# A change to a kernel

A Trainium2 kernel in raw Bass. Each change is traced through the code before it is run; then its result is given, and at the end why.

## The inputs

From the reference program:

~~~python
kernel_name = 'mk_decoder_preln_d1_seqx_r8_5b6403'
~~~

The reference program's inputs, by name, type and shape:

~~~text
x: float32 [32, 128, 128]
ctx_1024: float32 [32, 77, 128]
L0_attn_Wq: float32 [128, 128]
L0_attn_bq: float32 [128]
L0_attn_Wk: float32 [128, 128]
L0_attn_bk: float32 [128]
L0_attn_Wv: float32 [128, 128]
L0_attn_bv: float32 [128]
L0_attn_Wp: float32 [128, 128]
L0_attn_bp: float32 [128]
L0_xattn_Wq: float32 [128, 128]
L0_xattn_bq: float32 [128]
L0_xattn_Wk: float32 [128, 128]
L0_xattn_bk: float32 [128]
L0_xattn_Wv: float32 [128, 128]
L0_xattn_bv: float32 [128]
L0_xattn_Wo: float32 [128, 128]
L0_xattn_bo: float32 [128]
L0_ffn_Wg: float32 [128, 8]
L0_ffn_bg: float32 [8]
L0_ffn_W1: float32 [8, 128, 512]
L0_ffn_b1: float32 [8, 512]
L0_ffn_W2: float32 [8, 512, 128]
L0_ffn_b2: float32 [8, 128]
L0_ffn_gamma: float32 [128]
L0_ffn_beta: float32 [128]
~~~

## The kernel

This version passes the check below. Parts that the changes do not touch are left out, as marked.

~~~python
import concourse.bass as bass
from concourse import mybir
from contextlib import ExitStack
F32 = mybir.dt.float32
F16 = mybir.dt.float16
BF16 = mybir.dt.bfloat16
I32 = mybir.dt.int32
U32 = mybir.dt.uint32
ALU = mybir.AluOpType
ACT = mybir.ActivationFunctionType
AX = mybir.AxisListType
P = 128
SEQS, L, D, LC = 32, 128, 128, 77
H, HD = 16, 8
GS = 4
NG = SEQS // GS
TOK = GS * L
CTOK = GS * LC
NJ, NB = 4, 4
VW = 32
VG = 16
SCALE = 1.0 / 8.0 ** 0.5
EPS = 1e-5
E, HID = 8, 512
NTOK = SEQS * L
TOPK = 2
HC = HID // P
REGION = NTOK + P
ROUND = 8
NT = -(-((NTOK * TOPK) // P + E - 1) // ROUND) * ROUND
# ... lines 31 to 39 stand in the diff
class Step:
    def __init__(self, at, slot, cross):
        self.at, self.slot, self.cross = at, slot, cross
        self.seq = slot - LAG if cross else slot
        self.group, self.i = self.seq // GS, self.seq % GS
        self.keys = LC if cross else L
def steps_of():
    out = []
    for slot in range(SLOTS):
# ... lines 49 to 53 left out
STEPS = steps_of()
NS = len(STEPS)
SELF_STEP = {st.seq: st.at for st in STEPS if not st.cross}
CROSS_STEP = {st.seq: st.at for st in STEPS if st.cross}
def plan():
    items, jobs = {}, {}
    def put(step, turn, name, g):
        items.setdefault((step, turn), []).append((name, g))
    def job(step, what, g):
        jobs.setdefault((step, what), []).append(g)
    for g in range(NG):
# ... lines 65 to 107 stand in the diff
    return ITEMS.get((st.at, j), [])
def jobs_at(step, what):
    return JOBS.get((step, what), [])
FIRST_ITEMS = [(name, g) for g in range(2) for name in ("xnt", "q", "rq", "k", "rk", "v")]
STEP_ITEMS = [it for st in STEPS for j in range(NJ) for it in items_at(st, j)]
TAIL_ITEMS = [(name, NG - 1) for name in ("x3t", "log", "pos")]
ITEM_NO = {it: n for n, it in enumerate(FIRST_ITEMS + STEP_ITEMS + TAIL_ITEMS)}
def item(name, g):
    n = ITEM_NO[(name, g)]
    return n % 2, n // 2 + 1
def decoder_layer(nc, x, ctx_t, w_self, b_self, bp, w_cross, b_cross, bo, wg, bg, w1, b1, w2, b2,
# ... lines 119 to 121 left out
    with stack:
        def sb(name, shape, dt=F32):
            return stack.enter_context(nc.sbuf_tensor(name, shape, dt))
        def pb(name, shape, dt=F32):
            return stack.enter_context(nc.psum_tensor(name, shape, dt))
        def sem(name):
            return stack.enter_context(nc.semaphore(name))
        x_rows = x.rearrange("(g i) l d -> l g i d", i=GS)
        out_rows = out.rearrange("s l d -> l s d")
        routed = nc.dram_tensor("routed", (SPARE + P, PAYW), F32, kind="Internal").ap()
        expert_out = nc.dram_tensor("expert_out", (YROWS + P, D), F32, kind="Internal").ap()
        def parts_in_dram(name, width):
            return nc.dram_tensor(name, (2, P, width), F16, kind="Internal").ap()
        q_parts, k_parts = parts_in_dram("q_parts", TOK), parts_in_dram("k_parts", TOK)
        q2_parts, k2_parts = parts_in_dram("q2_parts", TOK), parts_in_dram("k2_parts", CTOK)
# ... lines 137 to 146 left out
        onesr = sb("onesr", [P, NB, P], BF16)
        idf = sb("idf", [P, P])
# ... lines 149 to 156 stand in the diff
        ebaser, iota8 = etab[:, 0, :], etab[:, 1, :]
# ... lines 158 to 171 stand in the diff
        rpart = sb("rpart", [P, 2, 2, TOK], F16)
        qs = sb("qs", [P, 2, NB, TOK], F16)
        ks = sb("ks", [P, 2, NB, TOK], F16)
        va = sb("va", [P, 2, GS * H * VW + VG])
# ... lines 176 to 184 stand in the diff
        rs2 = sb("rs2", [P, 1])
        xn2 = sb("xn2", [P, 2 * GS, D])
        x2t = sb("x2t", [P, TOK])
        q2part = sb("q2part", [P, 2, TOK], F16)
        q2s = sb("q2s", [P, 2, NB, TOK], F16)
# ... lines 190 to 193 left out
        rden = sb("rden", [P, H])
# ... lines 195 to 202 stand in the diff
        lg = sb("lg", [P, GS, E])
        top = sb("top", [P, GS, 8])
        topi = sb("topi", [P, GS, 8], U32)
        topf = sb("topf", [P, GS, TOPK])
        hot = sb("hot", [P, GS, TOPK, E])
        hotb = sb("hotb", [P, GS, E], BF16)
        gap = sb("gap", [P, GS])
        gexp = sb("gexp", [P, GS])
        gden = sb("gden", [P, GS])
        minus1 = sb("minus1", [P, GS])
        seen = sb("seen", [P, E])
        seenb = sb("seenb", [P, E], BF16)
        gsum = sb("gsum", [P, 2, E])
        slot = sb("slot", [P, GS, E])
        picked = sb("picked", [P, GS, TOPK, E])
        destf = sb("destf", [P, GS, TOPK])
        dest = sb("dest", [P, GS, TOPK], I32)
# ... lines 220 to 253 left out
        S = [pb(f"S{i}", [P, 512]) for i in range(2)]
        ST = [pb(f"ST{i}", [P, 512]) for i in range(2)]
        AV = pb("AV", [P, 512])
        SM = pb("SM", [P, 512])
        W = [pb(f"W{i}", [P, 512]) for i in range(2)]
        SUM = (S[0], S[1], ST[0], ST[1])
        SUMS = AV[:, 0:2 * L]
        PROJ, MAXT, TURNED, ROWS = SM[:, 0:D], SM[:, 0:64].bitcast(BF16), SM[:, 0:2 * L], SM[:, 0:L]
        s_ready = sem("s_ready")
        s_first = sem("s_first")
# ... lines 264 to 275 stand in the diff
        s_nmt = sem("s_nmt")
# ... lines 277 to 280 left out
        s_proj = sem("s_proj")
        s_res = sem("s_res")
# ... lines 283 to 290 left out
        s_raw1 = sem("s_raw1")
# ... lines 292 to 303 left out
        s_xn1 = sem("s_xn1")
        s_parts = sem("s_parts")
        s_x1 = sem("s_x1")
        s_xn2 = sem("s_xn2")
        s_gap = sem("s_gap")
        s_gexp = sem("s_gexp")
        s_keep = [sem(f"s_keep{i}") for i in range(2)]
# ... lines 311 to 321 stand in the diff
        s_out = sem("s_out")
        s_park = {name: sem(f"s_park_{name}") for name in ("q", "k", "q2", "k2")}
        s_rep = {name: sem(f"s_rep_{name}") for name in ("q", "k", "q2", "k2")}
        WARM = 16
# ... lines 326 to 329 left out
        def scat_count(g):
            return 16 * (GS * TOPK * (g + 1) + 1)
# ... lines 332 to 378 left out
        CONSTS = (
            (idb[:, :], ident_bf), (wraw2, w_cross[:, 0:2, :]), (wcross[:, :, :], w_cross[:, 2:4, :]),
            (bcross[:, :], b_cross), (bprow, bp.partition_broadcast(P)), (borow, bo.partition_broadcast(P)),
        ) + tuple((bqk2[32 * b:32 * b + 32, :], by_row(b_cross, 3, b)) for b in range(NB)) + tuple(
            (onesr[32 * j:32 * j + 32, :, :], ones_rows[32 * j:32 * j + 32, j, :, :]) for j in range(NJ))
        LATER = (
            (upperb[:, :], upper), (etab[:, :, :], ebase), (wgs[:, :], wg), (rowid[:, :, :], row_id),
            (bgrow[:, :], bg.partition_broadcast(P)), (b1s[:, :], b1),
# ... lines 387 to 393 stand in the diff
            sp.dma_start(xin[:, 0, :, :], x_rows[:, 0, :, :]).then_inc(s_x[0], 16)
            for dst, src in FIRST:
                sp.dma_start(dst, src).then_inc(s_first, 16)
# ... lines 397 to 410 stand in the diff
                sp.dma_start(ctxb[:, :], ctx_t[:, g * CTOK:(g + 1) * CTOK]).then_inc(s_ctx, 16)
# ... lines 412 to 414 left out
            def spread(name, dram, rows, g, first, last):
                sp.wait_ge(s_park[name], 16 * (g + 1))
                if g >= 2:
                    for k in range(2):
                        sp.wait_ge(s_st[k], NJ // 2 * (last[(g - 2) * GS + GS - 1] + 1))
                for c in range(4):
                    h = c // 2 if first else c % 2
                    sp.dma_start(rows[c::4, :, :], dram[h].rearrange("(b i) n -> i b n", b=NB)).then_inc(s_rep[name], 16)
            def park_q(g):
                sp.wait_ge(s_parts, 2 * g + 1)
                park("q", q_parts, rpart[:, 0, :, :], g)
            def park_k(g):
                sp.wait_ge(s_parts, 2 * g + 2)
                park("k", k_parts, rpart[:, 1, :, :], g)
            def spread_q(g):
# ... lines 430 to 442 stand in the diff
                at = slice(g * GS * D, (g + 1) * GS * D)
                sp.dma_start(xn3all[:, at].rearrange("p (i d) -> p i d", d=D), pay[:, g % 2, :, 0, 0:D]).then_inc(s_keep[g % 2], 16)
            for g in range(2):
                park_q(g)
                park_k(g)
                spread_q(g)
                spread_k(g)
# ... lines 450 to 476 stand in the diff
                    weights(n - 20)
            sp.wait_ge(s_scat, 16)
            sp.dma_start(routed[SPARE:SPARE + P, :], filler[:, :]).then_inc(s_fill, 16)
            sp.wait_ge(s_cnti, 1)
            for e in range(E):
                c = sp.value_load(countsi[0:1, e:e + 1], min_val=0, max_val=NTOK)
                sp.dma_start(routed[bass.ds(c + e * REGION, P), :], filler[:, :]).then_inc(s_fill, 16)
            sp.wait_ge(s_fill, 16 * (E + 1))
            sp.wait_ge(s_scat, scat_count(NG - 1))
            sp.wait_ge(s_tab, 1)
            def load(m, c):
                row = sp.value_load(tab[0:1, 1, bass.ds(m * ROUND + c, 1)], min_val=0, max_val=SPARE)
                sp.dma_start(xr[:, c, :], routed[bass.ds(row, P), :]).then_inc(s_xr[c], 16)
# ... lines 490 to 510 left out
        def _(pe):
            mm = nc.tensor.matmul
# ... lines 513 to 515 left out
            def heads_of(st, j, b):
                rows = slice(32 * j, 32 * j + 32)
# ... lines 518 to 524 left out
            def score(st, p, b):
                q, k = heads_of(st, row_tile(p), b)
                ins = mm(S[p % 2][:, b * st.keys:(b + 1) * st.keys], q, k, start=True, stop=True)
# ... lines 528 to 536 left out
            def shifted(st, m, beside):
# ... lines 538 to 544 left out
                def part(j, b):
                    rows = slice(32 * j, 32 * j + 32)
                    return rows, ST[j % 2][0:st.keys, b * L:(b + 1) * L]
                pair = (2 * m, 2 * m + 1)
                for b in range(NB):
                    for j in pair:
                        rows, o = part(j, b)
# ... lines 552 to 554 left out
                    for j in pair:
                        rows, o = part(j, b)
                        q, k = heads_of(st, j, b)
                        ins = mm(o, k, q, start=False, stop=True)
# ... lines 559 to 562 left out
            def values(st, m):
# ... lines 564 to 577 left out
            def maxima_turned(st):
                pe.wait_ge(s_max, NJ * st.at + NJ)
                if st.at >= 3:
                    pe.wait_ge(s_res, st.at - 2)
                tr(MAXT, nmp[:, st.at % 2, :, :].rearrange("p j c -> p (j c)"), idb[:, :]).then_inc(s_maxt, 1)
            def sums_turned(st):
# ... lines 584 to 586 left out
                else:
                    pe.wait_ge(s_res, st.at)
# ... lines 589 to 593 left out
                tr(ROWS, onorm[:, :, :].rearrange("p h c -> p (h c)"), idf[:, :]).then_inc(s_rows, 1)
# ... lines 595 to 601 stand in the diff
                if c > 1:
                    pe.wait_ge(s_wf[bank], c - 1)
                if name == "xnt":
                    pe.wait_ge(s_xn1, g * GS + GS)
                    for i in range(GS):
                        last = tr(w[:, i * L:(i + 1) * L], xn1[:, i, :], idf[:, :])
# ... lines 608 to 655 left out
            def dense(n, bank):
                some = onesr[:, :, :].rearrange("p b c -> p (b c)")
                for _ in range(n):
                    mm(bank, idb[:, :], some[:, 0:bank.shape[1]], start=True, stop=True)
# ... lines 660 to 685 left out
            pe.wait_ge(s_bvb, 2)
# ... lines 687 to 694 stand in the diff
                if st.at == 0:
# ... lines 696 to 699 left out
            values(STEPS[-1], 1)
# ... lines 701 to 758 left out
        def _(act):
# ... lines 760 to 776 left out
            def rows_out(st):
                act.wait_ge(s_rows, st.at + 1)
                if st.at:
                    act.wait_ge(s_proj, st.at)
                move(onormt[:, :], ROWS, s_onormt)
            def high_part(g, k):
                act.wait_ge(s_sum, 2 * g + k + 1)
                if g:
                    act.wait_ge(s_park["q" if k == 0 else "k"], 16 * g)
                act.activation(rpart[:, k, 0, :], ra[:, k, :], ACT.Copy).then_inc(s_rhi, 1)
            def work(name, g):
                bank, c = item(name, g)
# ... lines 789 to 791 left out
                act.wait_ge(s_w[bank], c)
                if name == "xnt":
                    move(xnt[:, :], w[:, :], s_wf[bank])
                elif name == "v":
                    move(va[:, g % 2, VG:].rearrange("p (n c) -> p n c", c=VW)[:, :, 0:HD],
                         w[:, :].rearrange("p (n c) -> p n c", c=HD), s_wf[bank])
                elif name == "k2":
                    if g:
                        act.wait_ge(s_park["k2"], 16 * g)
# ... lines 801 to 807 stand in the diff
                    move(x2t[:, :], w[:, :], s_wf[bank])
                elif name == "q2":
                    if g:
                        act.wait_ge(s_park["q2"], 16 * g)
                    act.activation(q2part[:, 0, :], w[:, :], ACT.Identity, bias=bqk2[:, 0:1]).then_inc(s_q2hi, 1)
                elif name == "x3t":
                    move(xn3t[:, :], w[:, :], s_wf[bank])
                    act.activation(pay[:, g % 2, :, 1, 0:D], pay[:, g % 2, :, 0, 0:D], ACT.Copy).then_inc(s_copy, 1)
            def gate(g):
                act.wait_ge(s_gap, g + 1)
                act.activation(gexp[:, :], gap[:, :], ACT.Exp).then_inc(s_gexp, 1)
            def step(st):
# ... lines 820 to 826 left out
                if after:
# ... lines 828 to 843 stand in the diff
            act.wait_ge(s_first, 16 * len(FIRST))
# ... lines 845 to 847 left out
            for name, g in FIRST_ITEMS:
                if name == "v":
                    act.wait_ge(s_set, SET_STEPS)
# ... lines 851 to 888 left out
        def _(dve):
            V = nc.vector
            dve.wait_ge(s_ready, 1)
            def bias_rows():
                dve.wait_ge(s_const, 16 * len(CONSTS))
# ... lines 894 to 912 stand in the diff
                if p == 0 and st.at >= 2:
                    dve.wait_ge(s_maxt, st.at - 1)
                V.tensor_reduce(nmp[:, st.at % 2, row_tile(p), 0:NB], S[p % 2][:, 0:NB * st.keys].rearrange("p (b k) -> p b k", b=NB),
                                AX.X, ALU.max, negate=True).then_inc(s_max, 1)
            def norm_rows(st):
# ... lines 918 to 920 left out
                o = TURNED.rearrange("p (h c) -> p h c", c=VG)
                V.reciprocal(rden[:, :], o[:, :, HD:HD + 1].rearrange("p h c -> p (h c)")).then_inc(s_rden, 1)
                dve.wait_ge(s_rden, st.at + 1)
# ... lines 924 to 940 stand in the diff
                dve.wait_ge(s_res, n + 1)
                V.bn_stats(st2[:, n % 2, :], row_of(st)).then_inc(s_raw2, 1)
# ... lines 943 to 945 left out
                V.bn_aggr(mv2[:, n % 2, :], st2[:, n % 2, :]).then_inc(s_x1, 1)
            def work(name, g):
                bank, c = item(name, g)
                w = W[bank]
                w3 = w[:, :].rearrange("p (i l) -> p i l", i=GS)
                if name in ("q", "rq", "k", "rk"):
                    n = ("q", "rq", "k", "rk").index(name)
                    table, to = (sinb, rb) if n % 2 else (cosb, ra)
                    dve.wait_ge(s_w[bank], c)
                    if n % 2 == 0 and g:
                        dve.wait_ge(s_parts, 2 * (g - 1) + n // 2 + 1)
                    V.scalar_tensor_tensor(
                        to[:, n // 2, :].rearrange("p (i l) -> p i l", i=GS), w3, bqk[:, n:n + 1],
                        table[:, :].unsqueeze(1).to_broadcast([P, GS, L]), ALU.add, ALU.mult).then_inc(s_wf[bank], 1)
# ... lines 960 to 976 left out
            def routed_step(g, n, ins, alone=False, wait=True):
                ins.then_inc(s_route, 1)
                if wait and alone:
                    dve.wait_ge(s_route, g * CHOOSE + n)
                elif wait:
                    dve.wait_ge(s_route, g * CHOOSE + n)
            def choose(g, w, bank, c):
                dve.wait_ge(s_w[bank], c)
                V.tensor_tensor(lg[:, :, :], w[:, 0:GS * E].rearrange("p (i e) -> p i e", e=E),
                                bgrow[:, :].unsqueeze(1).to_broadcast([P, GS, E]), ALU.add).then_inc(s_wf[bank], 1)
                dve.wait_ge(s_wf[bank], c)
# ... lines 988 to 991 left out
            def mark(g):
                n = 2 * GS
                dve.wait_ge(s_route, g * CHOOSE + n)
                routed_step(g, n + 1, V.tensor_copy(topf[:, :, :], topi[:, :, 0:TOPK]))
                routed_step(g, n + 2, V.tensor_tensor(
                    hot[:, :, :, :], iota8.unsqueeze(1).unsqueeze(1).to_broadcast([P, GS, TOPK, E]),
# ... lines 998 to 1026 stand in the diff
                    maxima(after, 0)
                    maxima(after, 1)
                if last:
                    residual(last)
                for g in jobs_at(st.at, "mark"):
# ... lines 1032 to 1054 left out
            for name, g in FIRST_ITEMS:
                if (name, g) == ("xnt", 1):
                    statistics(1)
                    normed_group(1)
# ... lines 1059 to 1064 stand in the diff
            for st in STEPS:
                step(st)
# ... lines 1067 to 1070 left out
            residual_statistics(STEPS[-1])
            for name, g in TAIL_ITEMS:
# ... lines 1073 to 1079 stand in the diff
                ins.then_inc(s_tabs, 1)
                nt += 1
                dve.wait_ge(s_tabs, nt)
# ... lines 1083 to 1147 left out
            def chunk_out(n):
# ... lines 1149 to 1156 left out
                V.tensor_tensor(x2all[:, at], xn3all[:, at], x2all[:, at], ALU.add).then_inc(s_fin, 1)
# ... lines 1158 to 1163 left out
        def _(pool):
# ... lines 1165 to 1167 left out
            def set_up():
                G.memset(va[:, :, :], 0.0).then_inc(s_set, 1)
# ... lines 1170 to 1199 stand in the diff
                    pool.wait_ge(s_wf[bank], c)
                G.tensor_tensor(ra[:, k, :], ra[:, k, :], rb[:, k, :], ALU.add).then_inc(s_sum, 1)
            def low_part(g, k):
                pool.wait_ge(s_rhi, 2 * g + k + 1)
                G.tensor_tensor(rpart[:, k, 1, :], ra[:, k, :], rpart[:, k, 0, :], ALU.subtract).then_inc(s_parts, 1)
            def norm_instance(st):
                n = st.at
                mean, var = mv2[:, n % 2, 0:1], mv2[:, n % 2, 1:2]
                pool.wait_ge(s_x1, n + 1)
                G.tensor_scalar(ve2[:, :], var, EPS, None, ALU.add).then_inc(s_nrm2, 1)
                pool.wait_ge(s_nrm2, 2 * n + 1)
# ... lines 1211 to 1219 stand in the diff
                        if g == 0:
                            pool.wait_ge(s_none, 4)
                        if g >= 2:
                            pool.wait_ge(s_scat, scat_count(g - 2))
# ... lines 1224 to 1290 stand in the diff
                turned(0, k)
                low_part(0, k)
            norm_group(1)
# ... lines 1294 to 1312 stand in the diff
            pool.wait_ge(s_fill, 16 * (E + 1))
            for n in range(CHUNKS):
                r = x2all[:, n * FC * D:(n + 1) * FC * D].rearrange("p (s d) -> p s d", d=D)
                G.tensor_tensor(r, r, betar[:, :].unsqueeze(1).to_broadcast([P, FC, D]), ALU.add).then_inc(s_xb, 1)
            def turn(m, c, has):
                if has(0):
# ... lines 1319 to 1322 left out
                    pool.indirect_dma_start(
                        out=expert_out,
                        out_offset=bass.IndirectOffsetOnAxis(ap=xr[:, c % ROUND, D + 1:D + 2].bitcast(U32), axis=0),
                        in_=yw[:, c % 4, :], in_offset=None, bounds_check=YROWS - 1, oob_is_err=False).then_inc(s_sc[c % 4], 16)
            expert_turns(pool, turn)
            def inverse_deviations(n):
                at = slice(n * FC, (n + 1) * FC)
                pool.wait_ge(s_nmean, n + 1)
                G.tensor_scalar(rsf[:, 1, at], mvf[:, at, 1], EPS, None, ALU.add).then_inc(s_rsf, 1)
                pool.wait_ge(s_rsf, 2 * n + 1)
                G.tensor_tensor(rsf[:, 0, at], rsf[:, 1, at], halff[:, at], ALU.pow).then_inc(s_rsf, 1)
# ... lines 1334 to 1344 left out
def layout(inputs):
# ... lines 1346 to 1379 left out
    rows = np.zeros((P, NJ, NB, P), bf16)
# ... lines 1381 to 1405 left out
~~~

## The check

Each version is built for the chip and then run in the instruction-level simulator with its race detector on. The run must end, and the outputs must be finite and agree with the reference within bounds. A version can fail by a data race, a semaphore race, a deadlock, NaN or inf, wrong values, a read of memory that it has not written, or a refusal by the build. The simulator fills memory that was never written with NaN and refuses most reads of bytes that still belong to an earlier tile.

## Change 1, to the kernel above

~~~diff
--- before.py
+++ after.py
@@ -31,9 +31,10 @@
 PAYW = D + 2
 SPARE = E * REGION
 YROWS = TOPK * NTOK
-LAG = 10
+LAG = 12
 AHEAD = 2
-RING = 12
+RING = 14
+XB = 4
 SLOTS = SEQS + LAG
 NORM = 3
 LATE = 55
@@ -65,43 +66,56 @@
         own = SELF_STEP[g * GS + GS - 1]
         if g >= 2:
             free = SELF_STEP[(g - 2) * GS + GS - 1]
-            job(free - 3, "statistics", g)
-            job(free - 2, "normed", g)
-            put(free - 1, 2, "xnt", g)
-            for j, name in enumerate(("q", "rq", "k", "rk")):
-                put(free, j, name, g)
-            job(free, "turned", g)
-            job(free + 1, "halved", g)
-            put(free + 1, 3, "v", g)
-            job(free + 3, "add_bias", g)
-        turned = own + NORM
+            made = free if g >= 4 else free - 5 + g
+            xnt = made - 1 if g >= 4 else made
+            if g >= 3:
+                job(xnt - 3, "statistics", g)
+                job(xnt - 2, "normed", g)
+            put(xnt, 1 if g >= 4 else 0, "xnt", g)
+            for k, names in enumerate((("q", "rq"), ("k", "rk"))):
+                put(made + k, 1, names[0], g)
+                put(made + k, 3, names[1], g)
+                job(made + k, "sum", (g, k))
+                job(made + k + 1, "high", (g, k))
+                job(made + k + 2, "low", (g, k))
+                job(made + k + 2, ("park_q", "park_k")[k], g)
+            job(max(free, made + 3), "spread", g)
+            put(free + 3 if g >= 4 else free + 1, 3, "v", g)
+        if g + 4 < NG:
+            job(own + 2, "load_x", g + 4)
+        need = CROSS_STEP[g * GS] - AHEAD
         free = CROSS_STEP[(g - 2) * GS + GS - 1] + 1 if g >= 2 else 0
-        asked = max(turned + 1, free)
-        keys = asked if g >= 2 else turned - 2
-        put(turned, 2, "x2t", g)
-        put(asked, 0, "q2", g)
-        put(keys, 2, "k2", g)
-        put(keys + 1, 2, "v2", g)
-        job(asked, "rows_q2", g)
-        job(keys, "rows_k2", g)
-        job(keys + 1, "load_ctx", g + 1)
+        asked, keys = min(own + 6, need - 3), min(own + 10, need - 3) if g else 3
+        values = min(own + 11, need - 1) if g else 5
+        put(own + 4, 1, "x2t", g)
+        put(asked, 1, "q2", g)
+        put(keys, 2 if keys == asked else 1, "k2", g)
+        put(values, 1, "v2", g)
+        job(asked, "park_q2", g)
+        job(keys, "park_k2", g)
+        job(max(asked, free), "spread_q2", g)
+        job(max(keys, free), "spread_k2", g)
+        job(values, "load_ctx", g + 1)
         last = CROSS_STEP[g * GS + GS - 1]
-        chosen = last + NORM
+        job(last + NORM, "keep", g)
         if last >= LATE:
-            put(chosen, 0, "x3t", g)
-            put(chosen, 2, "log", g)
-            chosen += 1
+            put(last + 3, 0, "x3t", g)
+            put(last + 3, 2, "log", g)
+            chosen = last + 4
+        elif g >= NG - 4:
+            put(last + 3, 2, "x3t", g)
+            put(last + 4, 0, "log", g)
+            chosen = last + 5
         else:
-            put(chosen, 3, "x3t", g)
-            put(chosen + 1, 1, "log", g)
-            chosen += 2
-        job(last + NORM, "keep", g)
+            put(last + 4, 1, "x3t", g)
+            put(last + 5, 3, "log", g)
+            chosen = last + 6
         if chosen < NS:
             job(chosen, "mark", g)
-            put(chosen, 1, "pos", g)
-            job(chosen, "place", g)
-            job(chosen + 1, "scatter", g)
-            job(chosen + 2, "scatter", g)
+            put(chosen, 3, "pos", g)
+            job(chosen, "count", g)
+            for i in range(GS):
+                job(chosen + 1 + i // 2 if g >= NG - 4 else chosen + 2 + i, "scatter", (g, i))
     return items, jobs
 ITEMS, JOBS = plan()
 def items_at(st, j):
@@ -149,8 +163,8 @@
         idb = sb("idb", [P, P], BF16)
         upperb = sb("upperb", [P, P], BF16)
         onesb = sb("onesb", [P, P], BF16)
-        cself = sb("cself", [P, D])
-        ccross = sb("ccross", [P, D])
+        c3 = sb("c3", [P, 2, D], BF16)
+        three_ones = sb("three_ones", [P, P], BF16)
         wgs = sb("wgs", [P, E])
         bgrow = sb("bgrow", [P, E])
         etab = sb("etab", [P, 2, E])
@@ -158,14 +172,13 @@
         rowid = sb("rowid", [P, SEQS, TOPK], I32)
         half = sb("half", [P, GS])
         free_mark = sb("free_mark", [P, 1])
-        xin = sb("xin", [P, 2, GS, D])
+        xin = sb("xin", [P, XB, GS, D])
         ctxb = sb("ctxb", [P, CTOK])
         st1 = sb("st1", [P, GS, 6])
         mv1 = sb("mv1", [P, GS, 2])
         rs1 = sb("rs1", [P, GS])
         ve1 = sb("ve1", [P, GS])
         xn1 = sb("xn1", [P, GS, D])
-        xc = sb("xc", [P, 2, GS, D])
         xnt = sb("xnt", [P, TOK])
         ra = sb("ra", [P, 2, TOK])
         rb = sb("rb", [P, 2, TOK])
@@ -176,9 +189,7 @@
         k2part = sb("k2part", [P, 2, CTOK], F16)
         k2s = sb("k2s", [P, 2, NB, CTOK], F16)
         va2 = sb("va2", [P, 2, GS * H * VW + VG])
-        X1S = 2
-        x1 = sb("x1", [P, X1S, D])
-        x1c = sb("x1c", [P, RING, D])
+        x1 = sb("x1", [P, RING, D])
         st2 = sb("st2", [P, 2, 6])
         mv2 = sb("mv2", [P, 2, 2])
         ve2 = sb("ve2", [P, 1])
@@ -195,8 +206,9 @@
         onorm = sb("onorm", [P, H, HD])
         onormt = sb("onormt", [P, L])
         x2all = sb("x2all", [P, SEQS * D])
-        raw = x2all[:, 0:10 * D].rearrange("p (k d) -> p k d", d=D)
+        raw = x2all[:, 0:12 * D].rearrange("p (k d) -> p k d", d=D)
         wraw, wraw2, bprow, borow, bvb = raw[:, 0:4, :], raw[:, 4:6, :], raw[:, 6, :], raw[:, 7, :], raw[:, 8:10, :]
+        cfull = raw[:, 10:12, :]
         xn3all = sb("xn3all", [P, SEQS * D])
         xn3t = sb("xn3t", [P, TOK])
         pay = sb("pay", [P, 2, GS, TOPK, PAYW])
@@ -264,12 +276,11 @@
         s_const = sem("s_const")
         s_later = sem("s_later")
         s_set2 = sem("s_set2")
-        s_x = [sem(f"s_xin{i}") for i in range(2)]
+        s_x = [sem(f"s_xin{i}") for i in range(XB)]
         s_ctx = sem("s_ctx")
         s_set = sem("s_set")
         s_perm = sem("s_perm")
         s_cb = sem("s_cb")
-        s_xfree = sem("s_xfree")
         s_S = [sem(f"s_S{i}") for i in range(2)]
         s_max = sem("s_max")
         s_maxt = sem("s_maxt")
@@ -311,11 +322,10 @@
         s_edges = sem("s_edges")
         s_pay = sem("s_pay")
         s_rowid = sem("s_rowid")
+        s_counted = sem("s_counted")
         s_place = sem("s_place")
-        s_last = sem("s_last")
         s_seen = sem("s_seen")
         s_copy = sem("s_copy")
-        s_x1c = sem("s_x1c")
         s_none = sem("s_none")
         s_hot = sem("s_hot")
         s_scat = sem("s_scat")
@@ -387,7 +397,8 @@
             (b2row[:, :], b2.rearrange("e d -> (e d)").partition_broadcast(P)),
             (gammar[:, :], gamma.partition_broadcast(P)), (betar[:, :], beta.partition_broadcast(P)),
         )
-        SET_STEPS = 5
+        SET_STEPS = 9
+        C3 = 9
         block = stack.enter_context(nc.Block())
         @block.sync
         def _(sp):
@@ -397,14 +408,16 @@
             sp.dma_start(xin[:, 1, :, :], x_rows[:, 1, :, :]).then_inc(s_x[1], 16)
             for dst, src in CONSTS:
                 sp.dma_start(dst, src).then_inc(s_const, 16)
+            for g in (2, 3):
+                sp.dma_start(xin[:, g, :, :], x_rows[:, g, :, :]).then_inc(s_x[g], 16)
             def weights(e):
                 at = slice(e * HID, (e + 1) * HID)
                 sp.dma_start(w1s[:, at], w1[e, :, :]).then_inc(s_wts, 16)
                 sp.dma_start(w2s[:, at].rearrange("p (c d) -> p c d", d=D),
                              w2[e, :, :].rearrange("(c p) d -> p c d", p=P)).then_inc(s_wts, 16)
             def load_x(g):
-                sp.wait_ge(s_xfree, g - 1)
-                sp.dma_start(xin[:, g % 2, :, :], x_rows[:, g, :, :]).then_inc(s_x[g % 2], 16)
+                sp.wait_ge(s_res, SELF_STEP[(g - XB) * GS + GS - 1] + 1)
+                sp.dma_start(xin[:, g % XB, :, :], x_rows[:, g, :, :]).then_inc(s_x[g % XB], 16)
             def load_ctx(g):
                 bank, c = item("v2", g - 1)
                 sp.wait_ge(s_w[bank], c)
@@ -430,13 +443,15 @@
                 spread("q", q_parts, qs[:, g % 2, :, :], g, True, SELF_STEP)
             def spread_k(g):
                 spread("k", k_parts, ks[:, g % 2, :, :], g, False, SELF_STEP)
-            def rows_q2(g):
+            def park_q2(g):
                 sp.wait_ge(s_q2lo, g + 1)
                 park("q2", q2_parts, q2part[:, :, :], g)
-                spread("q2", q2_parts, q2s[:, g % 2, :, :], g, True, CROSS_STEP)
-            def rows_k2(g):
+            def park_k2(g):
                 sp.wait_ge(s_k2lo, g + 1)
                 park("k2", k2_parts, k2part[:, :, :], g)
+            def spread_q2(g):
+                spread("q2", q2_parts, q2s[:, g % 2, :, :], g, True, CROSS_STEP)
+            def spread_k2(g):
                 spread("k2", k2_parts, k2s[:, g % 2, :, :], g, False, CROSS_STEP)
             def keep(g):
                 sp.wait_ge(s_xn2, CROSS_STEP[g * GS + GS - 1] + 1)
@@ -450,27 +465,29 @@
                 if g == 0:
                     sp.dma_start(ctxb[:, :], ctx_t[:, 0:CTOK]).then_inc(s_ctx, 16)
                     sp.dma_start(edges[:, :], tile_edge).then_inc(s_edges, 16)
-            for g in range(2, 4):
-                load_x(g)
             for dst, src in LATER:
                 sp.dma_start(dst, src).then_inc(s_later, 16)
             for n in range(NS + NORM):
-                for g in jobs_at(n, "turned"):
+                for g in jobs_at(n, "park_q"):
                     park_q(g)
-                for g in jobs_at(n, "halved"):
+                for g in jobs_at(n, "park_k"):
                     park_k(g)
+                for g in jobs_at(n, "park_q2"):
+                    park_q2(g)
+                for g in jobs_at(n, "park_k2"):
+                    park_k2(g)
+                for g in jobs_at(n, "spread"):
                     spread_q(g)
                     spread_k(g)
-                for g in jobs_at(n, "rows_q2"):
-                    rows_q2(g)
-                for g in jobs_at(n, "rows_k2"):
-                    rows_k2(g)
+                for g in jobs_at(n, "spread_q2"):
+                    spread_q2(g)
+                for g in jobs_at(n, "spread_k2"):
+                    spread_k2(g)
                 for g in jobs_at(n, "load_ctx"):
                     if g < NG:
                         load_ctx(g)
-                for g in jobs_at(n, "add_bias"):
-                    if g + 2 < NG:
-                        load_x(g + 2)
+                for g in jobs_at(n, "load_x"):
+                    load_x(g)
                 for g in jobs_at(n, "keep"):
                     keep(g)
                 if 20 <= n < 20 + E:
@@ -595,7 +612,10 @@
             def projected(st):
                 pe.wait_ge(s_onormt, st.at + 1)
                 w = wcross[:, 1, :] if st.cross else wself[:, 1, :]
-                mm(PROJ, onormt[:, :], w, start=True, stop=True).then_inc(s_proj, 1)
+                if st.at == 0:
+                    pe.wait_ge(s_cb, C3)
+                mm(PROJ, onormt[:, :], w, start=True, stop=False)
+                mm(PROJ, three_ones[0:96, :], c3[0:96, int(st.cross), :], start=False, stop=True).then_inc(s_proj, 1)
             def work(name, g):
                 bank, c = item(name, g)
                 w = W[bank]
@@ -687,8 +707,8 @@
             mm(S[0][:, 0:D], bvb[:, 0, :], wself[:, 1, :], start=True, stop=True).then_inc(s_cbp, 1)
             mm(S[1][:, 0:D], bvb[:, 1, :], wcross[:, 1, :], start=True, stop=True).then_inc(s_cbp, 1)
             pe.wait_ge(s_set, SET_STEPS)
+            dense(WARM, ST[0][:, :])
             pe.wait_ge(s_cb, 2)
-            dense(WARM, ST[0][:, :])
             for st in STEPS[0:AHEAD]:
                 for m in range(2):
                     scores(st, m)
@@ -801,7 +821,7 @@
                     act.activation(k2part[:, 0, :], w[:, 0:CTOK], ACT.Identity, bias=bqk2[:, 1:2]).then_inc(s_k2hi, 1)
                 elif name == "v2":
                     if g == 0:
-                        act.wait_ge(s_set2, 2)
+                        act.wait_ge(s_set2, 4)
                     move(va2[0:LC, g % 2, VG:].rearrange("p (n c) -> p n c", c=VW)[:, :, 0:HD],
                          w[0:LC, :].rearrange("p (n c) -> p n c", c=HD), s_wf[bank])
                 elif name == "x2t":
@@ -828,16 +848,14 @@
                     maxima_out(after)
                 background(st, 0)
                 background(st, 1)
-                for g in jobs_at(st.at, "halved"):
-                    high_part(g, 1)
                 exps(st, 2)
                 exps(st, 3)
                 for g in jobs_at(st.at, "mark"):
                     gate(g)
+                for g, k in jobs_at(st.at, "high"):
+                    high_part(g, k)
                 background(st, 2)
                 background(st, 3)
-                for g in jobs_at(st.at, "turned"):
-                    high_part(g, 0)
             def background(st, j):
                 for name, g in items_at(st, j):
                     work(name, g)
@@ -894,19 +912,34 @@
                 V.tensor_scalar(bvb[:, 0, :], idf[:, :], 0.0, bself[:, 4:5], ALU.mult, ALU.add).then_inc(s_bvb, 1)
                 V.tensor_scalar(bvb[:, 1, :], idf[:, :], 0.0, bcross[:, 2:3], ALU.mult, ALU.add).then_inc(s_bvb, 1)
                 dve.wait_ge(s_cbp, 2)
-                V.tensor_tensor(cself[:, :], S[0][:, 0:D], bprow, ALU.add).then_inc(s_cb, 1)
-                V.tensor_tensor(ccross[:, :], S[1][:, 0:D], borow, ALU.add).then_inc(s_cb, 1)
+                n = 0
+                def did(ins):
+                    nonlocal n
+                    n += 1
+                    ins.then_inc(s_cb, 1)
+                    dve.wait_ge(s_cb, n)
+                V.tensor_tensor(cfull[:, 0, :], S[0][:, 0:D], bprow, ALU.add).then_inc(s_cb, 1)
+                V.tensor_tensor(cfull[:, 1, :], S[1][:, 0:D], borow, ALU.add).then_inc(s_cb, 1)
+                n = 2
+                dve.wait_ge(s_cb, 2)
+                did(V.tensor_copy(c3[:, :, :], cfull))
+                for rows in (slice(32, 64), slice(64, 96)):
+                    for quarter in range(rows.start // 32, 3):
+                        part = slice(32 * quarter, 32 * quarter + 32)
+                        did(V.tensor_tensor(cfull[part], cfull[part], c3[part, :, :], ALU.subtract))
+                        did(V.tensor_copy(c3[part, :, :], cfull[part]))
+                assert n == C3
             def statistics(g):
-                dve.wait_ge(s_x[g % 2], (g // 2) * 16 + 16)
+                dve.wait_ge(s_x[g % XB], (g // XB) * 16 + 16)
                 for i in range(GS):
-                    V.bn_stats(st1[:, i, :], xin[:, g % 2, i, :]).then_inc(s_raw1, 1)
+                    V.bn_stats(st1[:, i, :], xin[:, g % XB, i, :]).then_inc(s_raw1, 1)
                 dve.wait_ge(s_raw1, g * GS + GS)
                 for i in range(GS):
                     V.bn_aggr(mv1[:, i, :], st1[:, i, :]).then_inc(s_st1, 1)
             def normed_group(g):
                 dve.wait_ge(s_nrm1, g * 2 + 2)
                 for i in range(GS):
-                    V.tensor_scalar(xn1[:, i, :], xin[:, g % 2, i, :], mv1[:, i, 0:1], rs1[:, i:i + 1],
+                    V.tensor_scalar(xn1[:, i, :], xin[:, g % XB, i, :], mv1[:, i, 0:1], rs1[:, i:i + 1],
                                     ALU.subtract, ALU.mult).then_inc(s_xn1, 1)
             def maxima(st, p):
                 dve.wait_ge(s_S[p % 2], NJ // 2 * st.at + p // 2 + 1)
@@ -924,17 +957,14 @@
                 V.tensor_tensor(onorm[:, :, :], o[:, :, 0:HD],
                                 rden[:, :].unsqueeze(2).to_broadcast([P, H, HD]), ALU.mult).then_inc(s_onorm, 1)
             def row_of(st):
-                return x2all[:, st.seq * D:(st.seq + 1) * D] if st.cross else x1[:, st.seq % X1S, :]
+                return x2all[:, st.seq * D:(st.seq + 1) * D] if st.cross else x1[:, st.seq % RING, :]
             def residual(st):
                 dve.wait_ge(s_proj, st.at + 1)
                 if st.cross:
-                    dve.wait_ge(s_x1c, st.seq + 1)
-                    more = x1c[:, st.seq % RING, :]
+                    dve.wait_ge(s_res, SELF_STEP[st.seq] + 1)
+                    more = x1[:, st.seq % RING, :]
                 else:
-                    dve.wait_ge(s_xfree, st.group + 1)
-                    if st.seq >= X1S:
-                        dve.wait_ge(s_x1c, st.seq - X1S + 1)
-                    more = xc[:, st.group % 2, st.i, :]
+                    more = xin[:, st.group % XB, st.i, :]
                 V.tensor_tensor(row_of(st), PROJ, more, ALU.add).then_inc(s_res, 1)
             def residual_statistics(st):
                 n = st.at
@@ -998,29 +1028,30 @@
                     topf[:, :, :].unsqueeze(3).to_broadcast([P, GS, TOPK, E]), ALU.is_equal))
                 V.tensor_tensor(hotb[:, :, :], hot[:, :, 0, :], hot[:, :, 1, :], ALU.add).then_inc(s_hot, 1)
                 V.tensor_tensor(gap[:, :], top[:, :, 1], top[:, :, 0], ALU.subtract).then_inc(s_gap, 1)
+            PLACE = 4
             def place(g, w, bank, c):
+                n = PLACE * g
+                def did(ins):
+                    nonlocal n
+                    n += 1
+                    ins.then_inc(s_place, 1)
+                    dve.wait_ge(s_place, n)
+                own = pay[:, g % 2, :, :, :]
+                dve.wait_ge(s_gexp, g + 1)
+                did(V.tensor_scalar(gden[:, :], gexp[:, :], 1.0, None, ALU.add))
+                did(V.reciprocal(own[:, :, 0, D], gden[:, :]))
+                V.tensor_tensor(own[:, :, 1, D], gexp[:, :], own[:, :, 0, D], ALU.mult).then_inc(s_rowid, 1)
+                V.tensor_copy(own[:, :, :, D + 1].bitcast(I32), rowid[:, g * GS:(g + 1) * GS, :]).then_inc(s_rowid, 1)
                 dve.wait_ge(s_w[bank], c)
                 V.tensor_tensor(slot[:, :, :], w[:, 0:GS * E].rearrange("p (i e) -> p i e", e=E),
                                 ebaser.unsqueeze(1).to_broadcast([P, GS, E]), ALU.add).then_inc(s_wf[bank], 1)
-                V.tensor_copy(pay[:, g % 2, :, :, D + 1].bitcast(I32), rowid[:, g * GS:(g + 1) * GS, :]).then_inc(s_rowid, 1)
-            def place_last():
-                n = 0
-                def did(ins):
-                    nonlocal n
-                    n += 1
-                    ins.then_inc(s_last, 1)
-                    dve.wait_ge(s_last, n)
-                bank, c = item("pos", NG - 1)
                 dve.wait_ge(s_wf[bank], c)
                 did(V.tensor_tensor(picked[:, :, :, :], hot[:, :, :, :],
                                     slot[:, :, :].unsqueeze(2).to_broadcast([P, GS, TOPK, E]), ALU.mult))
                 did(V.tensor_reduce(destf[:, :, :], picked[:, :, :, :], AX.X, ALU.add))
-                dve.wait_ge(s_scat, scat_count(NG - 2))
-                V.tensor_copy(dest[:, :, :], destf[:, :, :])
-                dve.wait_ge(s_gexp, NG)
-                did(V.tensor_scalar(gden[:, :], gexp[:, :], 1.0, None, ALU.add))
-                did(V.reciprocal(pay[:, (NG - 1) % 2, :, 0, D], gden[:, :]))
-                V.tensor_tensor(pay[:, (NG - 1) % 2, :, 1, D], gexp[:, :], pay[:, (NG - 1) % 2, :, 0, D], ALU.mult).then_inc(s_pay, 1)
+                if g:
+                    dve.wait_ge(s_scat, scat_count(g - 1))
+                V.tensor_copy(dest[:, :, :], destf[:, :, :]).then_inc(s_pay, 1)
             def step(st):
                 after, before, last = near(st, AHEAD), near(st, -1), near(st, -2)
                 if after:
@@ -1059,6 +1090,8 @@
                 work(name, g)
             bias_rows()
             dve.wait_ge(s_set, SET_STEPS)
+            statistics(2)
+            normed_group(2)
             for st in STEPS[0:AHEAD]:
                 for p in range(NJ):
                     maxima(st, p)
@@ -1073,7 +1106,6 @@
                 if name == "pos":
                     mark(g)
                 work(name, g)
-            place_last()
             nt = 0
             def did(ins):
                 nonlocal nt
@@ -1170,30 +1202,29 @@
                 G.memset(minus1[:, :], -1.0).then_inc(s_set, 1)
                 G.memset(halff[:, :], -0.5).then_inc(s_set, 1)
                 G.memset(nmp[:, :, :, :], 0.0).then_inc(s_set, 1)
-                pool.wait_ge(s_set, 4)
+                G.memset(three_ones[:, :], 0.0).then_inc(s_set, 1)
+                pool.wait_ge(s_set, 5)
+                for k in range(3):
+                    G.memset(three_ones[32 * k:32 * k + 1, :], 1.0).then_inc(s_set, 1)
+                    pool.wait_ge(s_set, 6 + k)
                 G.memset(va[:, :, VG:].rearrange("p r (n c) -> p r n c", c=VW)[:, :, :, HD], 1.0).then_inc(s_set, 1)
             def set_up_later():
                 pool.dma_start(filler[:, :], fill).then_inc(s_scat, 16)
                 G.memset(onesb[:, :], 1.0).then_inc(s_none, 1)
+                G.memset(seen[:, :], 0.0).then_inc(s_none, 1)
                 G.memset(seenb[:, :], 0.0).then_inc(s_none, 1)
-                G.memset(seen[:, :], 0.0).then_inc(s_none, 1)
                 G.memset(pay[:, :, :, :, :], 0.0).then_inc(s_none, 1)
-                G.memset(va2[:, :, :], 0.0).then_inc(s_set2, 1)
                 pool.wait_ge(s_none, 4)
-                pool.wait_ge(s_set2, 1)
-                G.memset(va2[:, :, VG:].rearrange("p r (n c) -> p r n c", c=VW)[:, :, :, HD], 1.0).then_inc(s_set2, 1)
                 G.tensor_copy(seenb[:, :], seen[:, :]).then_inc(s_seen, 1)
+            def set_up_values(k):
+                G.memset(va2[:, k, :], 0.0).then_inc(s_set2, 1)
+                pool.wait_ge(s_set2, 2 * k + 1)
+                G.memset(va2[:, k, VG:].rearrange("p (n c) -> p n c", c=VW)[:, :, HD], 1.0).then_inc(s_set2, 1)
             def norm_group(g):
                 pool.wait_ge(s_st1, g * GS + GS)
                 G.tensor_scalar(ve1[:, :], mv1[:, :, 1], EPS, None, ALU.add).then_inc(s_nrm1, 1)
                 pool.wait_ge(s_nrm1, g * 2 + 1)
                 G.tensor_tensor(rs1[:, :], ve1[:, :], half[:, :], ALU.pow).then_inc(s_nrm1, 1)
-            def add_bias(g):
-                pool.wait_ge(s_xn1, g * GS + GS)
-                if g >= 2:
-                    pool.wait_ge(s_x1, SELF_STEP[(g - 2) * GS + GS - 1] + 1)
-                G.tensor_tensor(xc[:, g % 2, :, :], xin[:, g % 2, :, :], cself[:, :].unsqueeze(1).to_broadcast([P, GS, D]),
-                                ALU.add).then_inc(s_xfree, 1)
             def turned(g, k):
                 for name in (("q", "rq"), ("k", "rk"))[k]:
                     bank, c = item(name, g)
@@ -1211,9 +1242,8 @@
                 G.tensor_tensor(rs2[:, :], ve2[:, :], half[:, 0:1], ALU.pow).then_inc(s_nrm2, 1)
                 pool.wait_ge(s_nrm2, 2 * n + 2)
                 if not st.cross:
-                    G.tensor_scalar(xn2[:, st.seq % (2 * GS), :], x1[:, st.seq % X1S, :], mean, rs2[:, :],
+                    G.tensor_scalar(xn2[:, st.seq % (2 * GS), :], x1[:, st.seq % RING, :], mean, rs2[:, :],
                                     ALU.subtract, ALU.mult).then_inc(s_xn2, 1)
-                    G.tensor_tensor(x1c[:, st.seq % RING, :], x1[:, st.seq % X1S, :], ccross[:, :], ALU.add).then_inc(s_x1c, 1)
                 else:
                     if st.i == 0:
                         g = st.group
@@ -1224,67 +1254,45 @@
                             pool.wait_ge(s_keep[g % 2], 16 * (g // 2))
                     G.tensor_scalar(pay[:, st.group % 2, st.i, 0, 0:D], x2all[:, st.seq * D:(st.seq + 1) * D], mean, rs2[:, :],
                                     ALU.subtract, ALU.mult).then_inc(s_xn2, 1)
-            PLACE = 10
-            def place_tokens(g):
-                n = 0
-                def did(ins):
-                    nonlocal n
-                    n += 1
-                    ins.then_inc(s_place, 1)
-                    pool.wait_ge(s_place, g * PLACE + n)
-                own = pay[:, g % 2, :, :, :]
-                pool.wait_ge(s_gexp, g + 1)
-                did(G.tensor_scalar(gden[:, :], gexp[:, :], 1.0, None, ALU.add))
-                did(G.tensor_tensor(own[:, :, 0, D], gden[:, :], minus1[:, :], ALU.pow))
-                did(G.tensor_tensor(own[:, :, 1, D], gexp[:, :], own[:, :, 0, D], ALU.mult))
+            def count(g):
                 bank, c = item("pos", g)
                 pool.wait_ge(s_wf[bank], c)
-                pool.wait_ge(s_rowid, g + 1)
+                G.tensor_tensor(gsum[:, :, :], hotb[:, 0:2, :], hotb[:, 2:4, :], ALU.add).then_inc(s_counted, 1)
+                for k in range(2):
+                    pool.wait_ge(s_counted, 3 * g + k + 1)
+                    G.tensor_tensor(seen[:, :], seen[:, :], gsum[:, k, :], ALU.add).then_inc(s_counted, 1)
+                pool.wait_ge(s_counted, 3 * g + 3)
+                G.tensor_copy(seenb[:, :], seen[:, :]).then_inc(s_seen, 1)
+            def scatter(g, i):
+                pool.wait_ge(s_pay, g + 1)
+                pool.wait_ge(s_rowid, 2 * g + 2)
                 pool.wait_ge(s_copy, g + 1)
-                did(G.tensor_tensor(gsum[:, :, :], hotb[:, 0:2, :], hotb[:, 2:4, :], ALU.add))
-                did(G.tensor_tensor(seen[:, :], seen[:, :], gsum[:, 0, :], ALU.add))
-                did(G.tensor_tensor(seen[:, :], seen[:, :], gsum[:, 1, :], ALU.add))
-                G.tensor_copy(seenb[:, :], seen[:, :]).then_inc(s_seen, 1)
-                did(G.tensor_tensor(picked[:, :, :, :], hot[:, :, :, :],
-                                    slot[:, :, :].unsqueeze(2).to_broadcast([P, GS, TOPK, E]), ALU.mult))
-                did(G.tensor_tensor(picked[:, :, :, 0:4], picked[:, :, :, 0:4], picked[:, :, :, 4:8], ALU.add))
-                did(G.tensor_tensor(picked[:, :, :, 0:2], picked[:, :, :, 0:2], picked[:, :, :, 2:4], ALU.add))
-                did(G.tensor_tensor(destf[:, :, :], picked[:, :, :, 0], picked[:, :, :, 1], ALU.add))
-                if g:
-                    pool.wait_ge(s_scat, scat_count(g - 1))
-                G.tensor_copy(dest[:, :, :], destf[:, :, :]).then_inc(s_pay, 1)
-                assert n == PLACE
-            def scatter(g, some):
-                pool.wait_ge(s_pay, g + 1)
-                for i in some:
-                    for k in range(TOPK):
-                        pool.indirect_dma_start(
-                            out=routed, out_offset=bass.IndirectOffsetOnAxis(ap=dest[:, i, k:k + 1].bitcast(U32), axis=0),
-                            in_=pay[:, g % 2, i, k, :], in_offset=None, bounds_check=SPARE - 1, oob_is_err=False).then_inc(s_scat, 16)
+                for k in range(TOPK):
+                    pool.indirect_dma_start(
+                        out=routed, out_offset=bass.IndirectOffsetOnAxis(ap=dest[:, i, k:k + 1].bitcast(U32), axis=0),
+                        in_=pay[:, g % 2, i, k, :], in_offset=None, bounds_check=SPARE - 1, oob_is_err=False).then_inc(s_scat, 16)
             def step(st):
                 n = st.at
                 for g in jobs_at(n, "normed"):
                     norm_group(g)
                 if n < LATE and near(st, -NORM):
                     norm_instance(near(st, -NORM))
-                for g in jobs_at(n, "halved"):
-                    low_part(g, 1)
-                for g in jobs_at(n, "add_bias"):
-                    add_bias(g)
-                for g in jobs_at(n, "turned"):
-                    turned(g, 0)
-                    low_part(g, 0)
-                    turned(g, 1)
-                for g in jobs_at(n, "place"):
-                    place_tokens(g)
-                for g in jobs_at(n, "scatter"):
-                    scatter(g, (0, 1) if g not in begun else (2, 3))
-                    begun.add(g)
+                for g, k in jobs_at(n, "low"):
+                    low_part(g, k)
+                for g, i in jobs_at(n, "scatter"):
+                    scatter(g, i)
+                if n in (1, 2):
+                    set_up_values(n - 1)
+                if n == 3:
+                    set_up_later()
+                for g, k in jobs_at(n, "sum"):
+                    turned(g, k)
+                for g in jobs_at(n, "count"):
+                    count(g)
                 if n >= LATE:
                     if n == LATE:
                         norm_instance(near(st, -NORM))
                     norm_instance(near(st, -2))
-            begun = set()
             set_up()
             norm_group(0)
             for k in range(2):
@@ -1294,19 +1302,17 @@
             for k in range(2):
                 turned(1, k)
                 low_part(1, k)
-            pool.wait_ge(s_cb, 2)
-            for g in range(2):
-                add_bias(g)
-            set_up_later()
+            norm_group(2)
             for st in STEPS:
                 step(st)
-            scatter(NG - 2, (0,))
+            scatter(NG - 2, 0)
             norm_instance(STEPS[-2])
-            scatter(NG - 2, (1, 2))
+            scatter(NG - 2, 1)
+            scatter(NG - 2, 2)
             norm_instance(STEPS[-1])
-            scatter(NG - 2, (3,))
-            pool.wait_ge(s_copy, NG)
-            scatter(NG - 1, range(GS))
+            scatter(NG - 2, 3)
+            for i in range(GS):
+                scatter(NG - 1, i)
             pool.wait_ge(s_x1, NS)
             for k in range(2):
                 pool.wait_ge(s_keep[k], 16 * NG // 2)
~~~

### Trace

Step 1. The hunks, in order.
- Constants: LAG 12, RING 14, XB 4.
- `plan()`: new times for xnt/q/k/v, x2t/q2/k2/v2, x3t/log/pos. New jobs sum, high, low, park_*, spread*, load_x, count, and scatter per (g, i).
- SBUF: `c3` and `three_ones` added. `cself`, `ccross`, `xc` and `x1c` go. `xin` has 4 slots, `x1` has 14, `cfull` = raw[10:12].
- Semaphores: s_x has 4, s_counted is new. s_xfree, s_last and s_x1c go. SET_STEPS and C3 are 9.
- SP: loads of xin 2 and 3, a new `load_x`, park split from spread.
- PE: `projected` gets a bias matmul, and the dense warm-up moves before the s_cb wait.
- ACT: v2 waits s_set2 4, `high_part` moves.
- DVE: `c3` split, statistics(2), residual sources, `place` for every group.
- Pool: set-up reordered, `count`, `scatter(g, i)`, new tail.

Step 2. Step numbers. Slots 0..11 give steps 0..11, slots 12..31 two each (12..51), slots 32..43 give 52..63. `steps_of` is partly left out, so each number in the middle span may be one higher. SELF_STEP: 3, 7, 11, 18/19, 26/27, 34/35, 42/43, 50/51 for group ends. CROSS_STEP group ends: 18/19, 26/27, 34/35, 42/43, 50/51, 55, 59, 63.

Step 3. Space. `xin` +4096 B, `xc` -4096, `cself` and `ccross` -1024, `c3` +512, `three_ones` +256. `x1` is 7168 against 1024+6144. The net is -256 B. Semaphores: +3, -3.

Step 4. Pool set-up counts. va, minus1, halff, nmp and three_ones give 5, which `pool.wait_ge(s_set, 5)` meets. Three row memsets give 6, 7, 8, each waited, and the last makes 9 = SET_STEPS. PE waits 9 before reading `three_ones`. Rows 0, 32 and 64 are 1, the rest 0.

Step 5. Is the bias split right? `bvb` is constant along its columns, so every row of S[0] is the same and `cfull` is equal on all partitions. The copy puts the bf16 high part everywhere. rows=(32,64) treats quarters 1 and 2, rows=(64,96) treats quarter 2 again. Partition 0 holds high, 32 the middle, 64 the low part. Increments: 2+1+4+2 = 9 = C3. Each `did` waits, so read-after-write on DVE is closed. The inputs of each subtract start in the same quadrant.

Step 6. The bias matmul: K=96, lhsT [96,128], rhs [96,128], output [128,128] in PROJ. The first matmul has start=True and clears the bits of bank SM; the second, next on PE, adds. The semaphore increment sits on the second, and PE completes matmuls in order. At step 0 PE waits s_cb 9, so `c3` is complete. Index int(st.cross) picks self or cross. Bias now enters once per residual, because `xc` and `x1c` are gone.

Step 7. Can dense before s_cb 2 collide? It writes ST[0]; `cfull` reads S[0] and S[1]. Its operands `idb` and `onesr` came with CONSTS, which s_bvb 2 already covers. Earlier set-up users of ST[0], if any, are in left-out lines.

Step 8. `cfull` aliases x2all for sequences 10 and 11. Cross residuals write those far later, on DVE, which has waited `s_cb` for each access to `cfull` by then.

Step 9. The `xin` ring. `load_x(4)` at SP step 5 waits s_res 4: all residuals of group 0 are done, and normed_group(0) came earlier on DVE. Pool no longer reads xin. s_x[0] goes to 32 and statistics(4) waits (4//4)*16+16 = 32. Load 7 comes at step 20/21, statistics(7) at about 30.

Step 10. The `x1` ring. Self s+14 comes in slot s+14, cross s in slot s+12, both on DVE, which waits `s_res` between them. Does Pool's read for self s finish first? Cross s needs q2 of its group, which came through xn2, s_xn2 and PE, so Pool's read of that instance lies behind the cross projection. Closed by `dve.wait_ge(s_proj, st.at + 1)`.

Step 11. `xn1` and `mv1` for group 2. DVE has passed q..rk of group 1, so PE finished xnt(1) before normed_group(2) writes `xn1`. normed_group(1) waited s_nrm1 4, so Pool read `mv1` before statistics(2). Pool reaches norm_group(2) after low_part(1,1), whose inputs come from FIRST_ITEMS; no cycle with DVE's wait for s_nrm1 6.

Step 12. Group 2: xnt (0,0), q (0,1), rq (0,3), k and rk in step 1. sum 0/1, high 1/2, low 2/3, park 2/3, spread 3. q needs s_parts 3, met by low(1,0). Group 3: xnt 5, park 7/8, spread 8, scores of 12 at step 10. q(3) needs s_parts 5, from Pool step 2. Group 4: xnt 10, park 13/14, spread 14, scores at 18. High, sum and low keep (g,k) order. v(g) at 4, 8, 14 precedes xnt(g+1) at 5, 10, 17, so `xnt` survives.

Step 13. Could a park overwrite DRAM parts whose spread was not yet issued? q2 asked/spread: g=2 17 / 19-20, g=3 24-25 / 27-28, g=4 32-33 / 35-36, g=5 40-41 / 43-44, g=6 48-49 / 51-52, g=7 55 / 56. Every park follows the previous spread in SP order. The body of `park` is left out, so its completion wait cannot be quoted.

Step 14. SP blocking. Each spread waits s_st for a step no later than its own n. Group 7 at 56 waits CROSS_STEP[23]=55; scores of 60 run at 58. Group 6 spreads at 51/52, scored at 54. No cycle.

Step 15. `xn2` and `va2`. x2t at own+4 precedes projected of sequence 4g+8 (at least own+5), so the slot is read before Pool rewrites it. v2(6) at 53 follows group 4's end at 51; v2(7) at 57 follows 55. `va2` memsets at Pool steps 1 and 2 reach s_set2 4, waited by ACT at step 5. x2t(7) at 54/55 follows norm of 50/51 at Pool step 53/54, before LATE.

Step 16. `set_up_later` now at step 3. After its memset, `pay` is first written by Pool at step 15 or later, after s_none 4. Seen and seenb are cleared before s_seen 1.

Step 17. `place`: four `did` calls = PLACE. s_rowid rises by 2 per group; scatter waits 2g+2. `dest` waits scat_count(g-1): place(5) at 59 needs scatters 57, 58; place(6) at 63 needs 60, 61. place(7) in the tail needs scatter(6, 0..3), which Pool issues before waiting s_pay 8. Norms of 62 and 63 between them need only DVE's residual statistics, done before the tail items. No deadlock. The `pay` slot g%2 is free, since place(g-1) waited scat_count(g-2).

Step 18. `count`: s_counted 3g+1, +2, +3 match. Can mark(g+1) overwrite `hotb` while Pool reads it? choose(g+1) depends on x3t(g+1), fed by a Pool norm issued after count(g) (for g=5: count at 59, norm of 59 at 61), and count(g) waited on its own increments. For g=6, norm(63) follows count(6). `gap` and `gexp` are covered by the s_gexp and s_gap chain.

Step 19. Scatter jobs for group 6 fall at 64 and 65, outside STEPS, and only the tail issues them: each once. Group 7 gets no count, as before.

Step 20. No fault found. The riskiest new access is DVE's overwriting of `hotb` against Pool's `count`, closed through `pool.wait_ge(s_counted, 3 * g + 3)` and the norm that follows. Next is the accumulated bias, closed by `pe.wait_ge(s_cb, C3)`. What remains open is in left-out lines, chiefly `park`. The forecast is a pass.

Verdict before the run: it passes the check (chance of passing: 82 in 100).

### Result

The version passed the check. It also gave the right result on a Trainium2 chip.

## Why change 1 passed

A near version deadlocked:

~~~text
DeadlockException: Deadlock detected!
simulate(): machine quiescent with 9 timeline(s) still parked — deadlock:
  Core 0: PL waits for an instruction of its own.
  The program has branches, so an instruction said to be still to come may never run.
  Core 0: PL is stuck at I-14341 (EventSemaphore, just before kernel.py:1251): s_scat (Sem165) is 592 and must be >= 656. PL I-14348 (DMACopy, kernel.py:1267) would add 16, but comes 4 instructions after this wait, on the same engine; 27 more instructions would add to it.
[cut]
~~~

From that version to this one:

~~~diff
--- before.py
+++ after.py
@@ -67,5 +67,5 @@
         if g >= 2:
             free = SELF_STEP[(g - 2) * GS + GS - 1]
-            made = free if g >= 4 else free - 3
+            made = free if g >= 4 else free - 5 + g
             xnt = made - 1 if g >= 4 else made
             if g >= 3:
@@ -81,5 +81,5 @@
                 job(made + k + 2, ("park_q", "park_k")[k], g)
             job(max(free, made + 3), "spread", g)
-            put(free + 3 if g >= 4 else free + 2, 3, "v", g)
+            put(free + 3 if g >= 4 else free + 1, 3, "v", g)
         if g + 4 < NG:
             job(own + 2, "load_x", g + 4)
@@ -103,4 +103,8 @@
             put(last + 3, 2, "log", g)
             chosen = last + 4
+        elif g >= NG - 4:
+            put(last + 3, 2, "x3t", g)
+            put(last + 4, 0, "log", g)
+            chosen = last + 5
         else:
             put(last + 4, 1, "x3t", g)
~~~

The tightest place is Pool's own program order near the end. The first cross instance of group 6 (sequence 24, slot 36, step 56) is normalised at Pool step 58 and first executes `pool.wait_ge(s_scat, scat_count(g - 2))`. With g = 6 that is scat_count(4) = 16·(8·5+1) = 656, and only Pool issues those scatters.

The near version stopped there: `s_scat` was 592 = 16·37, so group 4 had issued four of its eight DMAs. Its `last` is 51, which fits the message. It is below `LATE`, so group 4 took the `else` branch: chosen = 57, scatters at 58, 58, 59, 59. The last two instances came behind the wait on the same engine. The message says so: I-14348 "comes 4 instructions after this wait".

The passing version's `elif g >= NG - 4:` catches exactly g = 4, since groups 5 to 7 have `last` >= `LATE`. It gives `chosen = last + 5` = 56, so the scatters fall at 57, 57, 58, 58. In Pool's `step` the scatter loop stands before the `if n >= LATE:` norms, so all eight are issued before the wait at 58. The margin is zero steps.

The deciding rule comes from the code and the message: an in-order instruction stream cannot wait for increments it issues later.

The other two hunks do not explain this message. Likely they kept v of group 2 ahead of xnt of group 3; not run.

The trace in hindsight. The forecast was right, but no step decided the tightest point. Steps 17 and 19 place scatters correctly, yet step 17 tests only `place` waits and the tail. Its "The pay slot g%2 is free, since place(g-1) waited scat_count(g-2)" covers DVE's write only: Pool's norm writes group 6's slot from step 58, before place(5) at 59, behind its own wait for 656. That wait was never placed against scatter(4, 2) and scatter(4, 3) at 58. Step 20 accordingly names another access as riskiest.

Steps 7 and 13 rest partly on left-out lines (earlier ST[0] users, the body of `park`). Step 2's open numbers are settled likely by the near run: cross group ends at 19, 27, 35, 43, 51. The pass shows no fault from either doubt in that run.

To carry over. When a schedule change moves jobs on an engine that both issues DMAs and waits for their semaphore, compute for each such wait the step it runs at and confirm every increment it needs is issued earlier in that engine's program order. Include the order of calls within one step and groups at the boundary between schedule branches.
